# A change to a kernel

A Trainium2 kernel in Tile. Each change is traced through the code before it is run; then its result is given, and at the end why.

## The reference

~~~python
import numpy as np
import jax
import jax.numpy as jnp
def _softmax(x, axis=-1):
    return jax.nn.softmax(x, axis=axis)
def _gelu(x):
    return jax.nn.gelu(x, approximate=True)
def _silu(x):
    return jax.nn.silu(x)
def _sigmoid(x):
    return jax.nn.sigmoid(x)
def _layernorm(x, axis=-1, eps=1e-05):
    m = jnp.mean(x, axis=axis, keepdims=True)
    v = jnp.var(x, axis=axis, keepdims=True)
    return (x - m) / jnp.sqrt(v + eps)
def _scatter_add(tgt, idx, src, axis=0):
    return tgt.at[idx].add(src)
def _segment_sum(src, seg, n):
    return jax.ops.segment_sum(src, seg, n)
kernel_name = 'mk_gnn_ffn_d1_gnn_r8_36d904'
def setup_inputs(seed: int=0):
    np.random.seed(seed)
    _w = jnp.asarray
    def _rec_inputs():
        import jax
        import jax.numpy as jnp
        _gk = jax.random.key(seed)
        x = -0.0002117 + 1 * jax.random.normal(jax.random.fold_in(_gk, 1), (1250, 512), jnp.float32)
        src = jax.random.randint(jax.random.fold_in(_gk, 2), (40000,), 0, 1250, jnp.int32)
        dst = jax.random.randint(jax.random.fold_in(_gk, 3), (40000,), 0, 1250, jnp.int32)
        _o = jnp.argsort(dst, stable=True)
        src = src[_o]
        dst = dst[_o]
        return (x, src, dst)
    x, src, dst = _rec_inputs()
    def _L0_gnn_setup():
        import jax, jax.numpy as jnp
        import numpy as np
        N_NODES = 6250
        N_EDGES = 50000
        IN_DIM = 512
        OUT_DIM = 512
        key = jax.random.key(seed)
        k1, k2, k3, k4 = jax.random.split(key, 4)
        x = jax.random.normal(k1, (N_NODES, IN_DIM), dtype=jnp.float32)
        edge_index = jax.random.randint(k2, (2, N_EDGES), 0, N_NODES, dtype=jnp.int64)
        W = jax.random.normal(k3, (OUT_DIM, IN_DIM), dtype=jnp.float32) / np.sqrt(IN_DIM)
        b = jax.random.normal(k4, (OUT_DIM,), dtype=jnp.float32) * 0.01
        return {'x': x, 'edge_index': edge_index, 'W': W, 'b': b}
    _L0_gnn_all = _L0_gnn_setup()
    _L0_gnn_in = {k: v for k, v in _L0_gnn_all.items() if k in ('W', 'b')}
    del _L0_gnn_all
    def _L0_ffn_setup():
        import jax, jax.numpy as jnp
        import numpy as np
        B, T, D = (4, 1024, 512)
        E, F, CAP = (8, 256, 512)
        key = jax.random.key(seed)
        ks = jax.random.split(key, 6)
        s = 0.02
        return {'x': jax.random.normal(ks[0], (B, T, D), dtype=jnp.float32), 'Wr': jax.random.normal(ks[1], (D, E), dtype=jnp.float32) * s, 'W1': jax.random.normal(ks[2], (E, D, F), dtype=jnp.float32) * s, 'b1': jax.random.normal(ks[3], (E, F), dtype=jnp.float32) * s, 'W2': jax.random.normal(ks[4], (E, F, D), dtype=jnp.float32) * s, 'b2': jax.random.normal(ks[5], (E, D), dtype=jnp.float32) * s}
    _L0_ffn_all = _L0_ffn_setup()
    _L0_ffn_in = {k: v for k, v in _L0_ffn_all.items() if k in ('Wr', 'W1', 'b1', 'W2', 'b2')}
    del _L0_ffn_all
    return {'x': x, 'src': src, 'dst': dst, 'L0_gnn_W': _L0_gnn_in['W'], 'L0_gnn_b': _L0_gnn_in['b'], 'L0_ffn_Wr': _L0_ffn_in['Wr'], 'L0_ffn_W1': _L0_ffn_in['W1'], 'L0_ffn_b1': _L0_ffn_in['b1'], 'L0_ffn_W2': _L0_ffn_in['W2'], 'L0_ffn_b2': _L0_ffn_in['b2']}
def reference(x, src, dst, L0_gnn_W, L0_gnn_b, L0_ffn_Wr, L0_ffn_W1, L0_ffn_b1, L0_ffn_W2, L0_ffn_b2):
    import jax
    import jax.numpy as jnp
    def _L0_gnn_ref(x, edge_index, W, b):
        import jax, jax.numpy as jnp
        import numpy as np
        N_NODES = 6250
        N_EDGES = 50000
        IN_DIM = 512
        OUT_DIM = 512
        n = x.shape[0]
        loops = jnp.arange(n, dtype=edge_index.dtype)
        row = jnp.concatenate([edge_index[0], loops])
        col = jnp.concatenate([edge_index[1], loops])
        deg = jax.ops.segment_sum(jnp.ones(row.shape[0], dtype=x.dtype), row, num_segments=n)
        dis = jax.lax.rsqrt(deg)
        norm = dis[row] * dis[col]
        h = x @ W.T + b
        out = jax.ops.segment_sum(norm[:, None] * h[row], col, num_segments=n)
        return jax.nn.relu(out)
    def _L0_ffn_ref(x, Wr, W1, b1, W2, b2):
        import jax, jax.numpy as jnp
        import numpy as np
        B, T, D = (4, 1024, 512)
        E, F, CAP = (8, 256, 512)
        Bb, Tt, Dd = x.shape
        N = Bb * Tt
        C = min(CAP, N)
        x_flat = x.reshape(N, Dd)
        logits = x_flat @ Wr
        probs = jax.nn.softmax(logits, axis=0)
        vals, idx = jax.lax.top_k(probs.T, C)
        selected = x_flat[idx]
        h = jax.nn.gelu(jnp.einsum('ecd,edf->ecf', selected, W1) + b1[:, None, :], approximate=False)
        out_e = jnp.einsum('ecf,efd->ecd', h, W2) + b2[:, None, :]
        weighted = vals[..., None] * out_e
        output = jnp.zeros_like(x_flat).at[idx.reshape(-1)].add(weighted.reshape(-1, Dd))
        return output.reshape(Bb, Tt, Dd)
    edge_index = jnp.stack([src, dst])
    x = x + _L0_gnn_ref(_layernorm(x, axis=-1), edge_index, L0_gnn_W, L0_gnn_b)
    x = x + _L0_ffn_ref(_layernorm(x, axis=-1)[None], L0_ffn_Wr, L0_ffn_W1, L0_ffn_b1, L0_ffn_W2, L0_ffn_b2)[0]
    return x
_drawn_inputs = setup_inputs
def setup_inputs(seed=0):
    import zlib
    import numpy as np
    out = dict(_drawn_inputs(seed))
    spreads = {}
    factors = {'L0_gnn_b': 8.0,
     'L0_ffn_Wr': 8.0,
     'L0_ffn_W1': 8.0,
     'L0_ffn_b1': 52.506,
     'L0_ffn_W2': 8.0,
     'L0_ffn_b2': 64.0}
    for name, (base, spread) in spreads.items():
        noise = np.random.default_rng([zlib.crc32(name.encode()), seed]).standard_normal(out[name].shape)
        drawn = base * np.exp(spread * noise) if base else spread * noise
        out[name] = jnp.asarray(drawn.astype(out[name].dtype))
    for name, factor in factors.items():
        out[name] = (out[name] * factor).astype(out[name].dtype)
    return out
~~~

## The kernel

This version passes the check below. Parts that the changes do not touch are left out, as marked.

~~~python
from contextlib import ExitStack
import concourse.bass as bass
import concourse.tile as tile
from concourse import mybir
from concourse._compat import with_exitstack
F32 = mybir.dt.float32
F32R = mybir.dt.float32r
F16 = mybir.dt.float16
BF16 = mybir.dt.bfloat16
I32 = mybir.dt.int32
AF = mybir.ActivationFunctionType
ALU = mybir.AluOpType
AX = mybir.AxisListType
PSUM = bass.MemoryType.PSUM
DRAM = bass.MemoryType.DRAM
P = 128
EPS = 1e-5
CAP = 512
# ... lines 19 to 21 left out
BANK = 48
# ... lines 23 to 34 left out
def gnn_expert_choice_kernel(
    ctx: ExitStack,
    tc: tile.TileContext,
    x: bass.AP,
    dst: bass.AP,
    edges: bass.AP,
    gwT: bass.AP,
# ... lines 42 to 47 stand in the diff
    out: bass.AP,
):
    nc = tc.nc
    N, D = x.shape
    (NE,) = dst.shape
    E, F, _ = w2.shape
    NT = -(-N // P)
    NP = NT * P
    KD = D // P
    FJ = F // P
# ... lines 58 to 62 left out
    EC = NE // (ER * ECH)
    assert NSEG <= NG * P and NE == ER * ECH * EC and D == KD * P
    const = ctx.enter_context(tc.tile_pool(name="const", bufs=1))
    X = const.tile([P, NT, D], F32, name="X")
    xt = [X[:, t] for t in range(NT)]
# ... lines 68 to 70 left out
    ident = const.tile([P, P], F32, name="ident")
    id16 = const.tile([P, P], F16, name="id16")
    ones16 = const.tile([P, P], F16, name="ones16")
    eps = const.tile([P, 1], F32, name="eps")
    found = const.tile([P, NG], F32, name="found")
    dis = const.tile([P, NT], F32, name="dis")
    bad = const.tile([P, 1], I32, name="bad")
    deg = const.tile([P, NT], F32, name="deg")
# ... lines 79 to 91 stand in the diff
        nc.vector.bn_aggr(mv, stats)
        rstd = pool.tile([P, 1], F32, tag="rstd", name=f"rstd_{name}")
        nc.scalar.activation(rstd, mv[:, 1:2], AF.Sqrt, bias=eps)
        nc.vector.reciprocal(rstd, rstd)
        nc.vector.tensor_scalar(y, src_tile, mv[:, 0:1], rstd, op0=ALU.subtract, op1=ALU.mult)
# ... lines 97 to 100 left out
    p1 = tc.alloc_tile_pool(name="p1", bufs=1, side="right")
    work = tc.alloc_tile_pool(name="work", bufs=2, side="right")
    p2 = tc.alloc_tile_pool(name="p2", bufs=1, side="right")
    hot = tc.alloc_tile_pool(name="hot", bufs=3, side="right")
    psA = tc.alloc_tile_pool(name="psA", bufs=4, space=PSUM)
    psT = tc.alloc_tile_pool(name="psT", bufs=2, space=PSUM)
    psH = tc.alloc_tile_pool(name="psH", bufs=1, space=PSUM)
# ... lines 108 to 159 left out
    nc.vector.tensor_scalar(ident, diag, 0.0, None, op0=ALU.is_equal)
    nc.vector.tensor_scalar(id16, diag, 0.0, None, op0=ALU.is_equal)
# ... lines 162 to 166 left out
        pw = psH.tile([P, D], F32, tag="ph", name=f"pw{g}")
# ... lines 168 to 171 left out
        less = p2.tile([P, EC], F16, tag="less", name=f"less{g}")
# ... lines 173 to 203 left out
        nc.vector.scalar_tensor_tensor(k, hi, float(SEG), d, op0=ALU.mult, op1=ALU.add)
# ... lines 205 to 221 left out
    def check_found():
# ... lines 223 to 225 left out
        nc.tensor.matmul(pf, ones16, f16, start=True, stop=True)
        tot = work.tile([P, 1], F32, tag="tot", name="tot")
        nc.vector.tensor_reduce(tot, pf, AX.X, ALU.add)
        nc.vector.tensor_scalar(bad, tot, float(NE), None, op0=ALU.not_equal)
# ... lines 230 to 240 left out
    ADDED = ((6, 16),)
# ... lines 242 to 244 left out
    def degree(i, t):
        b0, b1 = ADDED[i]
        junk = work.tile([P, (b1 - b0) * BANK], BF16, tag="junk", name=f"junk{i}_{t}")
        nc.scalar.activation(
            junk, A[:, t, b0 * BANK : b1 * BANK].bitcast(F32), AF.Copy,
            accum_out=degp[:, i, t : t + 1],
# ... lines 251 to 267 left out
    def bank_mm(b):
        pa = psA.tile([P, NT, BANK], F32, tag="pa", name=f"cnt{b}")
# ... lines 270 to 293 left out
        return d0, n, pa
    def bank_out(d0, n, pa):
        nc.scalar.copy(A[:, :, d0 : d0 + n], pa[:, :, :n])
    gwh = p1.tile([P, KD, D], F32R, name="gwh")
# ... lines 298 to 318 stand in the diff
        nc.scalar.activation(y, xt[t], AF.Copy, accum_out=s[:, 0:1])
        nc.scalar.activation(s[:, 1:2], s[:, 0:1], AF.Copy, scale=-1.0 / D)
        nc.scalar.activation(y, xt[t], AF.Square, bias=s[:, 1:2], accum_out=s[:, 2:3])
        nc.scalar.activation(s[:, 2:3], s[:, 2:3], AF.Sqrt, bias=eps, scale=1.0 / D)
# ... lines 323 to 329 left out
        nc.scalar.activation(y, xt[t], AF.Identity, bias=s[:, 2:3], scale=s[:, 3:4])
        yt[t] = y
    def ln_bn(t):
        st = work.tile([P, 6], F32, tag="stats", name=f"st{t}")
# ... lines 334 to 344 left out
    def ln_dve(ts):
        st, mv, rs = {}, {}, {}
        for t in ts:
            st[t] = work.tile([P, 6], F32, tag="stats", name=f"st{t}")
# ... lines 349 to 378 left out
    def h_mm(t):
        ph = psH.tile([P, D], F32, tag="ph", name=f"ph{t}")
# ... lines 381 to 384 left out
        nc.tensor.matmul(ph, u, v, start=False, stop=True)
        phs[t] = ph
    def h_out(t):
        nc.scalar.copy(h[t], phs.pop(t))
    nc.sync.dma_start(gb2, gb[None, :].to_broadcast([BR, D]))
    load_x(nc.gpsimd, 2, 2)
    for k in range(KD):
# ... lines 392 to 404 stand in the diff
    nc.gpsimd.tensor_add(alone, alone, node)
    groups = [(s, s + SPG) for s in range(0, 12 * SPG, SPG)]
    s = 12 * SPG
    while s < NSEG:
        groups.append((s, min(NSEG, s + SPB)))
# ... lines 410 to 460 left out
    rt = tc.alloc_tile_pool(name="rt", bufs=1, side="right")
    wk = tc.alloc_tile_pool(name="wk", bufs=2, side="right")
    wp = tc.alloc_tile_pool(name="wp", bufs=1, side="right")
    zpool = tc.alloc_tile_pool(name="zp", bufs=1, side="right")
    rp = tc.alloc_tile_pool(name="rp", bufs=1, side="right")
    psP = ctx.enter_context(tc.tile_pool(name="psP", bufs=2, space=PSUM))
    psZ = ctx.enter_context(tc.tile_pool(name="psZ", bufs=2, space=PSUM))
    psU = ctx.enter_context(tc.tile_pool(name="psU", bufs=2, space=PSUM))
    psM = ctx.enter_context(tc.tile_pool(name="psM", bufs=2, space=PSUM))
    zh = zpool.tile([P, KD, NP], F32R, name="zh")
    zl = zpool.tile([P, KD, NP], F32R, name="zl")
    WN = KD * F
# ... lines 473 to 476 left out
    ws = {}
    def split_w(pool, e, raw, lo):
        wh = pool.tile([P, 2, WN], F32R, tag="wh", bufs=1, name=f"wh{e}")
        wl = pool.tile([P, 2, WN], F32R, tag="wl", bufs=1, name=f"wl{e}")
        for i in range(2):
            nc.scalar.copy(wh[:, i], raw[:, i])
            lo.tensor_sub(wl[:, i], raw[:, i], wh[:, i].bitcast(F32))
        ws[e] = tuple(
            (w[:, 0].rearrange("p (k f) -> p k f", k=KD), w[:, 1].rearrange("p (j d) -> p j d", j=FJ))
            for w in (wh, wl)
# ... lines 487 to 492 stand in the diff
    nc.sync.dma_start(b1_sb, b1T)
    R = P // E
    wrh = rt.tile([P, KD, E, R], F32R, name="wrh")
    wrl = rt.tile([P, KD, E, R], F32R, name="wrl")
# ... lines 497 to 501 left out
    jj = rt.tile([P, 4], I32, name="jj")
# ... lines 503 to 507 left out
    LEAST, MOST = 2.0**-31, 2.0 - 2.0**-23
    jt = rt.tile([P, len(SHIFTS)], I32, name="jt")
# ... lines 510 to 524 stand in the diff
    b4 = rt.tile([P, D], F32R, name="b4")
    nc.gpsimd.tensor_copy(b4, b4r)
    for b in (1, 3):
        q = slice(b * P // 4, (b + 1) * P // 4)
        nc.gpsimd.tensor_sub(b4[q], b4r[q], b4[q].bitcast(F32))
    v = rt.tile([P, NP], F32, name="v")
# ... lines 531 to 539 stand in the diff
        nc.vector.tensor_add(xt[i], xt[i], r)
        z = zlate[i] if i in zlate else wk.tile([P, D], F32, tag="z", bufs=2, name=f"z{i}")
        normalize(wk, z, xt[i], f"b{i}")
        n = min(P, N - i * P)
        nc.sync.dma_start(out[i * P : i * P + n, :], xt[i][:n])
        nc.sync.dma_start(zd[i * P : (i + 1) * P, :], z)
        return z
    def features(i, z):
        pz = psZ.tile([P, KD, P], F32, tag="pz", name=f"pz{i}")
# ... lines 549 to 553 left out
    def logits(g):
        n0, n = TOK[g]
        pl = psM.tile([P, 512], F32, tag="pm", name=f"pl{g}")
# ... lines 557 to 570 left out
    def slow():
        EW, UN = NE // ER, 8
        sl = tc.alloc_tile_pool(name="sl", bufs=1, side="right")
# ... lines 574 to 587 left out
        def clear(ps):
            nc.tensor.matmul(ps, none, ion[:, : ps.shape[1]], start=True, stop=False, skip_group_check=True)
        pd = psM.tile([P, 512], F32, tag="pm", name="pd")
        clear(pd[:, :NT])
        with tc.For_i(0, EW, UN) as i:
            c = sl.tile([ER, 2, UN], F32, tag="c", bufs=2, name="cd")
            nc.vector.tensor_copy(c, part[:, :2, bass.ds(i, UN)])
            for u in range(UN):
                sh = sl.tile([ER, P], F16, tag="sh", name="shd")
                nc.vector.tensor_scalar(sh, ion[:, :P], c[:, 0, u : u + 1], None, op0=ALU.is_equal)
                th = sl.tile([ER, NT], F16, tag="th", bufs=2, name="thd")
                nc.vector.tensor_scalar(th, ion[:, :NT], c[:, 1, u : u + 1], None, op0=ALU.is_equal)
                nc.tensor.matmul(pd[:, :NT], sh, th, start=False, stop=False, skip_group_check=True)
        ratio = sl.tile([P, NT], F32, name="ratio")
# ... lines 602 to 607 stand in the diff
            nc.vector.tensor_add(u, hh[t].bitcast(F32), hl[t].bitcast(F32))
            nc.vector.tensor_scalar(u, u, ratio[:, t : t + 1], None, op0=ALU.mult)
            nc.scalar.copy(hh[t], u)
            nc.vector.tensor_sub(hl[t], u, hh[t].bitcast(F32))
        for i in range(NT):
# ... lines 613 to 620 left out
            acc.append(psZ.tile([P, 512], F32, tag="pz", name=f"acc{i}_2"))
# ... lines 622 to 641 left out
            pa = psP.tile([P, D], F32, tag="pa", name=f"ps{i}") if i < NT - 1 else last
            for t0 in range(0, NT, 4):
                n = min(4, NT - t0)
                cnt = acc[t0 // 4].rearrange("p (t d) -> p t d", d=P)[:, :n]
# ... lines 646 to 649 left out
                for t in range(n):
                    for m, (a, u) in enumerate(((ah, hh), (ah, hl), (al, hh), (al, hl))):
                        nc.tensor.matmul(
                            pa, a[:, t], u[t0 + t], start=t0 + t + m == 0, stop=t0 + t == NT - 1 and m == 3
                        )
            if i < NT - 1:
                after(i, finish(i, pa))
# ... lines 657 to 662 stand in the diff
                nc.tensor.matmul(pas[i], a, hh[t], start=t == 0, stop=False)
                nc.tensor.matmul(pas[i], a, hl[t], start=False, stop=t == NT - 1)
        with tc.manual_schedule():
# ... lines 666 to 669 left out
            for i in range(2, NT):
                pas.append(psP.tile([P, D], F32, tag="pa", name=f"pa{i}") if i < NT - 1 else last)
# ... lines 672 to 682 left out
    last = psU.tile([P, D], F32, tag="pu", name="last")
    with tc.If(nc.values_load(bad[0:1, 0:1]) > 0) as c:
        slow()
    with c.Else():
        fast()
# ... lines 688 to 694 stand in the diff
    def fetch(e, i):
        raws[e, i] = r = me.tile([P, WN], F32, tag=f"raw{i}", bufs=1, name=f"raw{e}_{i}")
        load_w(nc.sync, r, e, i)
    for i in range(2):
# ... lines 699 to 711 stand in the diff
        f = slice(j * P, (j + 1) * P)
        for m, (w, z) in enumerate(((w1h, a), (w1l, a), (w1h, b))):
            for k in range(KD):
                nc.tensor.matmul(pu[:, :n], w[:, k, f], z[:, k], start=m + k == 0, stop=m == 2 and k == KD - 1)
                yield n
        return pu
    def down(e, a, b, po, js=range(FJ)):
        (_, w2h), (_, w2l) = ws[e]
        for j in js:
            for m, (u, w) in enumerate(((a, w2h), (a, w2l), (b, w2h))):
                nc.tensor.matmul(po, u[:, j], w[:, j], start=m + j == 0, stop=m == 2 and j == FJ - 1)
                yield D
    def activate(e, j, pu, n, h, l, lo, name):
        hf = wk.tile([P, 512], F32, tag="r", name=f"hf{name}")
# ... lines 726 to 749 stand in the diff
    nc.gpsimd.memset(prob[:, N:], 0.0)
    def fill(us):
        cols = us * 2400
        while cols > 0:
            n = next(filler, None)
            if n is None:
                return
            cols -= n
    def run(g, n=None):
        while n != 0:
            try:
                next(g)
            except StopIteration as end:
# ... lines 763 to 775 stand in the diff
        if e + 1 < E:
            fetch(e + 1, i)
        if i == 1:
            ws[e] = tuple(
                (w[:, 0].rearrange("p (k f) -> p k f", k=KD), w[:, 1].rearrange("p (j d) -> p j d", j=FJ))
                for w in (wh, wl)
            )
    n0, n = TOK[2]
    pl = psM.tile([P, 512], F32, tag="pm", name="pl2")
    zts, pzs = {}, {}
    i0, i1 = NT - 2, NT - 1
    def last_turn(i):
        pzs[i] = psZ.tile([P, KD, P], F32, tag="pz", name=f"pz{i}")
# ... lines 789 to 806 left out
    for i in (i0, i1):
        zts[i] = wk.tile([P, KD, P], F32, tag="z", bufs=2, name=f"zt{i}")
    last_turn(i0)
    nc.vector.tensor_copy(zts[i0], pzs[i0])
# ... lines 811 to 818 stand in the diff
    nc.vector.tensor_copy(zts[i1][:, KD // 2 :], pzs[i1][:, KD // 2 :])
    fill(0.3)
# ... lines 821 to 828 stand in the diff
    unit = re.tile([P, 1], I32, name="unit")
# ... lines 830 to 838 stand in the diff
        pt = psZ.tile([P, 4, P], F32, tag="pz", name=f"pt{t0}")
# ... lines 840 to 859 stand in the diff
            if s == WHOLE - 1:
                nc.vector.tensor_scalar(unit, c, 0x7F800000, None, op0=ALU.bitwise_and)
            if s == WHOLE:
                nc.vector.tensor_scalar(units, scales, unit.bitcast(F32), None, op0=ALU.mult)
            nc.vector.scalar_tensor_tensor(d, pj[:, 0:1], float(1 << sh), mark, op0=ALU.mult, op1=ALU.add)
        else:
            u = s - WHOLE - 1
            m = c.bitcast(F32)
# ... lines 868 to 874 stand in the diff
            )
        c = d
        if s == 0:
# ... lines 878 to 899 stand in the diff
    fill(0.4)
    def before(v, name):
        pr = psM.tile([P, 512], F32, tag="pm", name=name)
        pv = pr[:, : E * NT].rearrange("p (e t) -> p e t", e=E)
# ... lines 904 to 919 left out
    fill(0.8)
    left = re.tile([P, E], F32, name="left")
    nc.vector.tensor_scalar(left, pg[:, :E], -1.0, float(CAP), op0=ALU.mult, op1=ALU.add)
    sel = re.tile(TE, F16, name="sel")
# ... lines 924 to 933 stand in the diff
    pr_ = re.tile(TE, I32, name="pr_")
    nc.vector.tensor_scalar(pr_, posi, P - 1, None, op0=ALU.bitwise_and)
    pq = re.tile(TE, I32, name="pq")
    nc.vector.tensor_scalar(pq, posi, 7, None, op0=ALU.logical_shift_right)
    CQ = CAP // P
# ... lines 939 to 942 left out
    row2 = re.tile([P, E, NT, 2], BF16, name="row2")
    q4 = re.tile([P, E, NT, CQ], BF16, name="q4")
    VI, VW = 2, 3
    vals = re.tile([P, E, NT, VI + VW], BF16, name="vals")
# ... lines 947 to 954 stand in the diff
        n = [P, e1 - e0, NT, 2]
        nc.vector.scalar_tensor_tensor(
            row2[:, e0:e1], pr_[:, e0:e1, :, None].to_broadcast(n), 1.0,
            sel[:, e0:e1, :, None].to_broadcast(n), op0=ALU.add, op1=ALU.mult,
        )
        n = [P, e1 - e0, NT, CQ]
        nc.vector.tensor_tensor(
# ... lines 962 to 969 stand in the diff
        nc.vector.tensor_copy(vals[:, :, :, 2], wsel)
        nc.vector.tensor_sub(rest, wsel, vals[:, :, :, 2])
# ... lines 972 to 975 left out
    def place(e, v0, v1):
        n = v1 - v0
        if e not in rhs:
            rhs[e] = me.tile([P, NT, P], BF16, tag="rh", name=f"rh{e}")
            one_hot(rhs[e], iob, row2[:, e], P)
        rv = me.tile([P, NT, CQ, n], BF16, tag="rv", name=f"rv{e}_{v0}")
        nc.vector.tensor_mul(
            rv, q4[:, e, :, :, None].to_broadcast([P, NT, CQ, n]),
            vals[:, e, :, None, v0:v1].to_broadcast([P, NT, CQ, n]),
        )
        rvs[e] = rv, v0, v1
    def placed(e):
        rv, v0, v1 = rvs[e]
        n = v1 - v0
        pi = psM.tile([P, 512], F32, tag="pm", name=f"pi{e}_{v0}")
        for t in range(NT):
            nc.tensor.matmul(
                pi[:, : CQ * n], rhs[e][:, t], rv[:, t].rearrange("p q v -> p (q v)"), start=t == 0, stop=t == NT - 1
            )
        pv = me.tile([P, CQ, n], F32, tag="pv", name=f"pv{e}_{v0}")
        nc.vector.tensor_copy(pv, pi[:, : CQ * n].rearrange("p (q v) -> p q v", v=n))
        if v0 == 0:
            idx[e] = re.tile([P, CQ], I32, name=f"idx{e}")
            nc.vector.scalar_tensor_tensor(idx[e], pv[:, :, 0], float(P), pv[:, :, 1], op0=ALU.mult, op1=ALU.add)
        if v1 == VI + VW:
            a = VI - v0
            wgt[e] = re.tile([P, CQ], F32, name=f"wgt{e}")
            nc.vector.tensor_add(wgt[e], pv[:, :, a + 1], pv[:, :, a + 2])
            nc.vector.tensor_add(wgt[e], wgt[e], pv[:, :, a])
    zg = {}
    def gather(e, qs=range(CQ)):
        for q in qs:
            zg[e, q] = me.tile([P, D], F32, tag="zg", bufs=8, name=f"zg{e}_{q}")
            nc.gpsimd.indirect_dma_start(
# ... lines 1010 to 1030 stand in the diff
            n = min(4, NT - t0)
            pt = psZ.tile([P, 4, P], F32, tag="pz", name=f"pw{t0}")
            for t in range(n):
                nc.tensor.transpose(pt[:, t, :], w4[:, t0 + t].rearrange("p b c -> p (b c)"), ident)
# ... lines 1035 to 1052 stand in the diff
    gs = {}
    def turn(e, q):
        if q == 0:
            gs[e] = tuple(mg.tile([P, KD, CAP], F32R, tag=g, name=f"{g}{e}") for g in ("gh", "gl"))
        gh, gl = gs[e]
        pz = psZ.tile([P, KD, P], F32, tag="pz", name=f"pg{e}_{q}")
        for k in range(KD):
            nc.tensor.transpose(pz[:, k, :], zg[e, q][:, k * P : (k + 1) * P], ident)
# ... lines 1061 to 1096 stand in the diff
            high_w(2, 0)
            place(4, 0, VI + VW)
        else:
# ... lines 1100 to 1102 left out
            for j in range(FJ):
# ... lines 1104 to 1108 left out
                pu = run(g)
                activate(e, j, pu, CAP, eh[:, j], el[:, j], nc.vector, f"{e}_{j}")
                next_turn(2 * j + 1)
            if more:
                high_w(e + 1, 1)
# ... lines 1114 to 1142 stand in the diff
                    low_w(2, 0, nc.vector)
                    high_w(2, 1)
                if q == 1:
                    placed(4)
                if q == 3:
                    low_w(2, 1, nc.vector)
                    weights_t()
# ... lines 1150 to 1162 stand in the diff
    from concourse.bass_utils import run_bass_kernel_spmd
    x, b1 = np.asarray(x), np.asarray(L0_ffn_b1)
    given = {
        "x": x,
        "dst": dst,
        "edges": np.pad(np.stack([src, dst], axis=1), ((0, SEGCAP), (0, 0)), constant_values=-1),
        "gwT": np.asarray(L0_gnn_W).T,
# ... lines 1170 to 1175 stand in the diff
    }
    nc = bacc.Bacc("TRN2", target_bir_lowering=False, num_devices=1)
    arrays, args = {}, []
    for name in _INS:
        a = np.ascontiguousarray(given[name])
        arrays[f"in_{name}"] = a
        args.append(
            nc.dram_tensor(f"in_{name}", a.shape, mybir.dt.from_np(a.dtype), kind="ExternalInput").ap()
        )
    args.append(nc.dram_tensor("out_0", x.shape, F32, kind="ExternalOutput").ap())
# ... lines 1186 to 1189 left out
~~~

## The check

Each version is built for the chip and then run in the instruction-level simulator with its race detector on. The run must end, and the outputs must be finite and agree with the reference within bounds. A version can fail by a data race, a semaphore race, a deadlock, NaN or inf, wrong values, a read of memory that it has not written, or a refusal by the build. The simulator fills memory that was never written with NaN and refuses most reads of bytes that still belong to an earlier tile. Tile gives a tile its slot at its first write; tiles of one tag take their slots in the order in which the code first writes them, while other ready work may be reordered; a deadlock over slots is found when the kernel is built.

## Change 1, to the kernel above

~~~diff
--- before.py
+++ after.py
@@ -42,6 +42,7 @@
     gb: bass.AP,
     wr: bass.AP,
     w1: bass.AP,
+    b1: bass.AP,
     b1T: bass.AP,
     w2: bass.AP,
     b2: bass.AP,
@@ -79,13 +80,14 @@
     b1_sb = const.tile([P, E * FJ], F32, name="b1_sb")
     dram = ctx.enter_context(tc.tile_pool(name="dram", bufs=1, space=DRAM))
     zd = dram.tile([NP, D], F32, name="zd")
+    hd = dram.tile([NP, F], F32, name="hd")
     TAIL = N - (NT - 1) * P
     def load_x(q, t, n=1):
         if t + n == NT:
             q.dma_start(xt[t][:TAIL], x[t * P :, :])
         else:
             q.dma_start(X[:, t : t + n], x[t * P : (t + n) * P, :].rearrange("(u p) d -> p u d", p=P))
-    def normalize(pool, y, src_tile, name):
+    def normalize(pool, y, src_tile, name, eps=eps):
         stats = pool.tile([P, 6], F32, tag="stats", name=f"stats_{name}")
         nc.vector.bn_stats(stats, src_tile)
         mv = pool.tile([P, 2], F32, tag="mv", name=f"mv_{name}")
@@ -298,21 +300,19 @@
     gwl = p1.tile([P, KD, D], F32R, name="gwl")
     BR = 33
     gb2 = p1.tile([BR, D], F32, name="gb2")
-    gbh = p1.tile([BR, D], F32R, name="gbh")
     gbs = p1.tile([BR, D], F32R, name="gbs")
     one2 = p1.tile([BR, P], F32R, name="one2")
     one1 = p1.tile([1, P], F32, name="one1")
     nc.vector.memset(one1, 1.0)
+    def bias_rows(parts, ones, b):
+        nc.gpsimd.tensor_copy(parts, b)
+        nc.gpsimd.tensor_sub(parts[BR - 1 :], b[BR - 1 :], parts[BR - 1 :].bitcast(F32))
+        nc.gpsimd.tensor_scalar(ones, ones16[:BR], 0.0, None, op0=ALU.mult)
+        for r in (0, BR - 1):
+            nc.gpsimd.tensor_copy(ones[r : r + 1], ones16[r : r + 1])
     yt, sp, pp, lns, phs = {}, {}, {}, {}, {}
     def w_low(k):
         nc.gpsimd.tensor_sub(gwl[:, k], gw[:, k], gwh[:, k].bitcast(F32))
-    def b_high():
-        nc.scalar.copy(one2, ones16[:BR])
-        nc.scalar.copy(gbh, gb2)
-    def b_split():
-        nc.gpsimd.tensor_scalar(gbs, gb2, 0.0, None, op0=ALU.mult)
-        nc.gpsimd.tensor_copy(gbs[:1], gb2[:1])
-        nc.gpsimd.tensor_sub(gbs[BR - 1 :], gb2[BR - 1 :], gbh[BR - 1 :].bitcast(F32))
     def ln_stats(t):
         s = work.tile([P, 4], F32, tag="lns", bufs=4, name=f"lns{t}")
         y = work.tile([P, D], F32, tag="y", bufs=4, name=f"y{t}")
@@ -392,13 +392,12 @@
         nc.scalar.copy(gwh[:, k], gw[:, k])
         if k == 1:
             ln_dve((0, 1))
-    b_high()
     for t in range(4, NT - 1, 2):
         load_x(nc.gpsimd, t, min(2, NT - 1 - t))
     load_x(nc.gpsimd, NT - 1)
     for k in range(KD):
         w_low(k)
-    b_split()
+    bias_rows(gbs, one2, gb2)
     nc.gpsimd.iota(node, pattern=[[P, NT]], base=0, channel_multiplier=1, allow_small_or_imprecise_dtypes=True)
     nc.gpsimd.tensor_scalar(alone, node, float(ADDED[0][0] * BANK), None, op0=ALU.is_lt)
     nc.gpsimd.tensor_scalar(node, node, float(ADDED[-1][1] * BANK), None, op0=ALU.is_ge)
@@ -487,6 +486,14 @@
         )
     wr_sb = rt.tile([P, KD, E], F32, name="wr_sb")
     nc.sync.dma_start(wr_sb, wr.rearrange("(k p) e -> p k e", p=P))
+    nc.gpsimd.tensor_scalar(wr_sb, wr_sb, 1.0 / 64, None, op0=ALU.mult)
+    xs = wk.tile([P, D], F32, bufs=1, name="xs")
+    xeps = rt.tile([P, 1], F32, name="xeps")
+    b0r = xs[:BR, :F]
+    nc.sync.dma_start(b0r, b1[0:1, :].to_broadcast([BR, F]))
+    b0s = rt.tile([BR, F], F32R, name="b0s")
+    one0 = rt.tile([BR, P], F32R, name="one0")
+    bias_rows(b0s, one0, b0r)
     raw0 = rp.tile([P, 2, WN], F32, name="raw0")
     for i in range(2):
         load_w(nc.sync, raw0[:, i], 0, i)
@@ -510,15 +517,23 @@
     for s, sh in enumerate(SHIFTS):
         nc.vector.tensor_scalar(jt[:, s : s + 1], jj[:, 1:2], sh, None, op0=ALU.logical_shift_left)
     nc.vector.tensor_scalar(jt[:, 0:1], jt[:, 0:1], BASE, None, op0=ALU.bitwise_or)
-    jf = rt.tile([P, 3], F32, name="jf")
+    jf = rt.tile([P, 5], F32, name="jf")
     nc.vector.tensor_scalar(jf[:, 0:1], jj[:, 1:2], 0.0, None, op0=ALU.is_gt)
     nc.vector.tensor_copy(jf[:, 1:2], jj[:, 2:3])
     nc.vector.tensor_copy(jf[:, 2:3], jj[:, 1:2])
+    nc.vector.tensor_scalar(jf[:, 3:4], jj[:, 1:2], 1.0, None, op0=ALU.add)
+    nc.vector.tensor_scalar(jf[:, 4:5], jj[:, 1:2], 0.0, None, op0=ALU.is_equal)
     iei = rp.tile([P, P], F32, name="iei")
     nc.gpsimd.iota(iei, pattern=[[1, E], [0, R]], base=0, channel_multiplier=0, allow_small_or_imprecise_dtypes=True)
     same = rt.tile([P, P], F16, name="same")
     nc.vector.tensor_scalar(same, iei, jf[:, 1:2], jf[:, 0:1], op0=ALU.is_equal, op1=ALU.mult)
-    b4r = rp.tile([P, D], F32, name="b4r")
+    same1 = rt.tile([P, P], F16, name="same1")
+    nc.vector.tensor_scalar(same1, iei, jf[:, 1:2], None, op0=ALU.is_equal)
+    firsts = rt.tile([P, E], F32, name="firsts")
+    nc.vector.tensor_scalar(firsts, iei[:, ::R], jf[:, 1:2], jf[:, 4:5], op0=ALU.is_equal, op1=ALU.mult)
+    LATE = 2
+    zlate = {NT - LATE: wk.tile([P, D], F32, bufs=1, name="zlate")}
+    b4r = zlate[NT - LATE]
     nc.gpsimd.memset(b4r, 0.0)
     for b in range(4):
         nc.sync.dma_start(b4r[b * P // 4 : b * P // 4 + E], b2)
@@ -531,9 +546,11 @@
     nc.gpsimd.memset(v[:, N:], 4.0)
     TOK = [(0, 512), (512, 512), (1024, N - 1024)]
     mx = rt.tile([P, 5], F32, name="mx")
-    LATE = 2
-    zlate = {NT - LATE: wk.tile([P, D], F32, bufs=1, name="zlate")}
     rp.release()
+    def scale_last(root, eng):
+        r = root[:, NT - 1 : NT]
+        eng.tensor_scalar(xs, xt[NT - 1], r, None, op0=ALU.mult)
+        eng.tensor_scalar(xeps, r, r, EPS, op0=ALU.mult, op1=ALU.mult)
     def finish(i, pa):
         r = wk.tile([P, D], F32, tag="r", name=f"r{i}")
         nc.scalar.activation(r, pa, AF.Relu, scale=dis[:, i : i + 1])
@@ -602,6 +619,7 @@
         nc.vector.tensor_scalar(ratio, pd[:, :NT], 1.0, None, op0=ALU.add)
         nc.scalar.activation(ratio, ratio, AF.Sqrt)
         nc.vector.reciprocal(dis, ratio)
+        scale_last(ratio, nc.vector)
         nc.vector.tensor_mul(ratio, dis, deg)
         for t in range(NT):
             u = wk.tile([P, D], F32, tag="r", name=f"v{t}")
@@ -657,6 +675,7 @@
         sl.release()
     def fast():
         pas = [psP.tile([P, D], F32, tag="pa", name=f"pa{i}") for i in range(2)]
+        scale_last(deg, nc.gpsimd)
         def add_up(i, ts):
             for t in ts:
                 a = A[:, t, i * P : (i + 1) * P]
@@ -688,7 +707,6 @@
     for q in (hh_pool, hpool, adj):
         q.release()
     re = tc.alloc_tile_pool(name="re", bufs=1)
-    dn = tc.alloc_tile_pool(name="dn", bufs=1)
     me = tc.alloc_tile_pool(name="me", bufs=2)
     ctx.enter_context(tc.manual_schedule(engines={nc.tensor.engine, nc.vector.engine, nc.scalar.engine}))
     raws = {}
@@ -699,13 +717,12 @@
         fetch(1, i)
     minus = re.tile([P, P], F16, name="minus")
     nc.gpsimd.tensor_scalar(minus, id16, jf[:, 2:3], -1.0, op0=ALU.mult, op1=ALU.mult)
+    minus1 = re.tile([P, P], F16, name="minus1")
+    nc.gpsimd.tensor_scalar(minus1, id16, jf[:, 3:4], -1.0, op0=ALU.mult, op1=ALU.mult)
     scales = re.tile([P, 3], F32, name="scales")
     for s, sh in enumerate(SHIFTS[-3:]):
         nc.gpsimd.memset(scales[:, s : s + 1], 2.0 ** (sh - 23))
-    hd = tc.alloc_tile_pool(name="hd", bufs=1)
-    hdh = hd.tile([P, FJ, NP], F32R, name="hdh")
-    hdl = hd.tile([P, FJ, NP], F32R, name="hdl")
-    y0 = dn.tile([P, NT, D], F32, name="y0")
+    mo = tc.alloc_tile_pool(name="mo", bufs=2)
     def up(e, j, n, a, b, name):
         (w1h, _), (w1l, _) = ws[e]
         pu = psU.tile([P, 512], F32, tag="pu", name=name)
@@ -726,24 +743,27 @@
         nc.scalar.activation(hf[:, :n], pu[:, :n], AF.Gelu, bias=b1_sb[:, e * FJ + j : e * FJ + j + 1])
         nc.scalar.copy(h, hf[:, :n])
         lo.tensor_sub(l, hf[:, :n], h.bitcast(F32))
-    def dense_up(c):
-        n0, n = ((0, 512), (512, 512), (1024, 256))[c]
-        for j in range(FJ):
-            s = slice(n0, n0 + n)
-            pu = yield from up(0, j, n, zh[:, :, s], zl[:, :, s], f"u0_{c}_{j}")
-            activate(0, j, pu, n, hdh[:, j, s], hdl[:, j, s], nc.gpsimd, f"0_{c}_{j}")
-    def dense_down(t):
-        c = slice(t * P, (t + 1) * P)
-        po = (psU if t % 2 else psP).tile([P, D], F32, tag="pu" if t % 2 else "pa", name=f"o0_{t}")
-        yield from down(0, hdh[:, :, c], hdl[:, :, c], po)
-        nc.scalar.copy(y0[:, t], po)
+    gelus = []
+    def turn_out():
+        if gelus:
+            t, pu = gelus.pop(0)
+            hf = mo.tile([P, F], F32, tag="hf", bufs=3, name=f"hf0_{t}")
+            nc.scalar.activation(hf, pu[:, :F], AF.Gelu)
+            nc.sync.dma_start(hd[t * P : (t + 1) * P, :], hf)
     def dense():
-        yield from dense_up(0)
-        yield from dense_up(1)
-        yield from dense_up(2)
-        nc.scalar.activation(prob[:, :N], v[:, :N], AF.Exp, scale=-64.0, accum_out=tot[:, 0:1])
+        (w1h, _), (w1l, _) = ws[0]
         for t in range(NT):
-            yield from dense_down(t)
+            if len(gelus) > 1:
+                turn_out()
+            c = slice(t * P, (t + 1) * P)
+            pu = psU.tile([P, 512], F32, tag="pu", name=f"u0_{t}")
+            for m, (z, w) in enumerate(((zh, w1h), (zh, w1l), (zl, w1h))):
+                for k in range(KD):
+                    nc.tensor.matmul(pu[:, :F], z[:, k, c], w[:, k], start=m + k == 0, stop=False)
+                    yield F
+            nc.tensor.matmul(pu[:, :F], one0, b0s, start=False, stop=True)
+            gelus.append((t, pu))
+            yield F
     filler = dense()
     prob = re.tile([P, NP], F32, tag="prob", name="prob")
     tot = re.tile([P, 2], F32, name="tot")
@@ -763,13 +783,14 @@
                 return end.value
             n = n and n - 1
     w_parts = {}
-    def high_w(e, i):
+    def high_w(e, i, half=None):
         pool = me if e % 2 else wp
-        if i == 0:
+        if i == 0 and not half:
             w_parts[e] = tuple(
                 pool.tile([P, 2, WN], F32R, tag=g, bufs=1, name=f"{g}{e}") for g in ("wh", "wl")
             )
-        nc.scalar.copy(w_parts[e][0][:, i], raws[e, i])
+        c = slice(None) if half is None else slice(half * WN // 2, (half + 1) * WN // 2)
+        nc.scalar.copy(w_parts[e][0][:, i, c], raws[e, i][:, c])
     def low_w(e, i, eng):
         wh, wl = w_parts[e]
         eng.tensor_sub(wl[:, i], raws[e, i], wh[:, i].bitcast(F32))
@@ -811,8 +832,14 @@
     fill(0.9)
     last_logits(i0)
     zlate[i1] = re.tile([P, D], F32, name="zlast")
-    finish(i1, last)
+    ylast = re.tile([P, D], F32, name="ylast")
+    nc.vector.scalar_tensor_tensor(ylast, last, 0.0, xs, op0=ALU.max, op1=ALU.add)
+    normalize(wk, zlate[i1], ylast, f"b{i1}", xeps)
+    nc.gpsimd.tensor_scalar(xt[i1], ylast, dis[:, i1 : i1 + 1], None, op0=ALU.mult)
+    nc.sync.dma_start(out[i1 * P :, :], xt[i1][:TAIL])
+    nc.sync.dma_start(zd[i1 * P :, :], zlate[i1])
     last_max(i0)
+    turn_out()
     fill(1.4)
     last_turn(i1)
     nc.scalar.copy(zts[i1][:, : KD // 2], pzs[i1][:, : KD // 2])
@@ -821,8 +848,10 @@
     last_logits(i1)
     last_max(i1)
     nc.vector.tensor_reduce(mx[:, 4:5], mx[:, :4], AX.X, ALU.max)
-    nc.vector.tensor_scalar(v[:, n0:N], pl[:, :n], mx[:, 4:5], -1.0 / 64, op0=ALU.subtract, op1=ALU.mult)
-    nc.vector.tensor_scalar(v[:, :n0], v[:, :n0], mx[:, 4:5], -1.0 / 64, op0=ALU.subtract, op1=ALU.mult)
+    SIGNS = 600
+    nc.scalar.activation(v[:, :SIGNS], v[:, :SIGNS], AF.Identity, bias=mx[:, 4:5], scale=-1.0)
+    nc.vector.tensor_scalar(v[:, n0:N], pl[:, :n], mx[:, 4:5], -1.0, op0=ALU.subtract, op1=ALU.mult)
+    nc.vector.tensor_scalar(v[:, SIGNS:n0], v[:, SIGNS:n0], mx[:, 4:5], -1.0, op0=ALU.subtract, op1=ALU.mult)
     fill(1.5)
     cand = [re.tile([P, 1], I32, name=f"cand{i}") for i in range(2)]
     mark = re.tile([P, 1], I32, name="mark")
@@ -830,9 +859,11 @@
     units = re.tile([P, 3], F32, name="units")
     cnt = re.tile([P, 1], F32, name="cnt")
     ok16 = re.tile([P, 1], F16, name="ok16")
-    less = re.tile([P, N], BF16, tag="less", name="less")
+    less = re.tile([P, N - SIGNS], BF16, name="less")
+    sign = re.tile([P, SIGNS], BF16, name="sign")
+    sum_ = re.tile([P, 1], F32, name="sum_")
+    most = re.tile([P, 1], F32, name="most")
     TE = [P, E, NT]
-    probT = re.tile(TE, F32, name="probT")
     vT = re.tile(TE, F32, name="vT")
     def to_tokens(a, aT, t0):
         n = min(4, NT - t0)
@@ -840,20 +871,21 @@
         for t in range(n):
             nc.tensor.transpose(pt[:, t, :], a[:, (t0 + t) * P : (t0 + t + 1) * P], ident)
         nc.scalar.copy(aT[:, :, t0 : t0 + n], pt.rearrange("p t (e r) -> p e t r", r=R)[:, :, :n, 0])
-    def to_end():
-        for t0 in range(0, NT, 4):
-            to_tokens(prob, probT, t0)
     c = jt[:, 0:1]
     S = len(SHIFTS)
     WHOLE = S - 4
     for s, sh in enumerate(SHIFTS):
+        nc.scalar.activation(sign, v[:, :SIGNS], AF.Sign, bias=c.bitcast(F32), scale=-1.0, accum_out=sum_)
         nc.vector.tensor_scalar(
-            less, v[:, :N], c.bitcast(F32), None, op0=ALU.is_lt, op1=ALU.add, accum_out=cnt
-        )
+            less, v[:, SIGNS:N], c.bitcast(F32), None, op0=ALU.is_lt, op1=ALU.add, accum_out=cnt
+        )
+        turn_out()
         pj = psM.tile([P, 512], F32, tag="pm", name=f"pj{s}")
-        nc.tensor.matmul(pj[:, 0:1], minus, ones16[:, 0:1], start=True, stop=False)
-        nc.vector.tensor_scalar(ok16, cnt, float(CAP), None, op0=ALU.is_lt)
-        nc.tensor.matmul(pj[:, 0:1], same, ok16, start=False, stop=True)
+        end = s + 1 == S
+        nc.tensor.matmul(pj[:, 0:1], (minus, minus1)[end], ones16[:, 0:1], start=True, stop=False)
+        nc.vector.tensor_scalar(most, cnt, -2.0, float(2 * CAP - SIGNS), op0=ALU.mult, op1=ALU.add)
+        nc.vector.tensor_tensor(ok16, sum_, most, op=ALU.is_lt)
+        nc.tensor.matmul(pj[:, 0:1], (same, same1)[end], ok16, start=False, stop=True)
         d = cand[s % 2]
         if s <= WHOLE:
             nc.vector.tensor_tensor(mark, c, jt[:, s + 1 : s + 2], op=ALU.bitwise_or)
@@ -868,7 +900,7 @@
             if s + 1 < S:
                 m = mark.bitcast(F32)
                 nc.vector.scalar_tensor_tensor(
-                    m, units[:, u + 1 : u + 2], jf[:, 2:3], c.bitcast(F32), op0=ALU.mult, op1=ALU.add
+                    m, units[:, u + 1 : u + 2], jf[:, 3:4] if s + 2 == S else jf[:, 2:3], c.bitcast(F32), op0=ALU.mult, op1=ALU.add
                 )
             nc.vector.scalar_tensor_tensor(
                 d.bitcast(F32), pj[:, 0:1], units[:, u : u + 1], m, op0=ALU.mult, op1=ALU.add
@@ -878,22 +910,19 @@
             for t0 in range(0, NT, 4):
                 to_tokens(v, vT, t0)
             nc.gpsimd.tensor_scalar(vT, vT, LEAST, MOST, op0=ALU.max, op1=ALU.min)
-            fill(0.9)
+            fill(0.6)
             last_split(i0)
         elif s == 1:
             last_split(i1)
-            high_w(1, 0)
-            fill(1.75)
-        elif s == 2:
-            high_w(1, 1)
-            fill(1.75)
-        elif s == S - 2:
-            low_w(1, 0, nc.gpsimd)
-            fill(1.75)
-        elif s == S - 1:
-            pass
-        else:
-            fill(1.75)
+            fill(1.0)
+        elif s < 4:
+            high_w(1, 0, s - 2)
+            fill(1.0)
+        elif s < S - 1:
+            high_w(1, 1, s - 4)
+            if s == 4:
+                low_w(1, 0, nc.gpsimd)
+            fill(1.0)
     bar = c.bitcast(F32)
     pb = psZ.tile([P, 4, P], F32, tag="pz", name="pb")
     nc.tensor.transpose(pb[:, 0, :], bar.to_broadcast([P, P]), ident)
@@ -924,10 +953,7 @@
     nc.vector.tensor_tensor(sel, pe, left[:, :, None].to_broadcast(TE), op=ALU.is_lt)
     nc.vector.tensor_mul(sel, sel, eq)
     nc.vector.tensor_add(sel, sel, gt)
-    nc.vector.reciprocal(tot[:, 1:2], tot[:, 0:1])
     pos = before(sel, "pos")
-    nc.scalar.activation(prob[:, :N], prob[:, :N], AF.Copy, scale=tot[:, 1:2])
-    nc.scalar.activation(tot[:, 0:1], tot[:, 0:1], AF.Gelu)
     fill(1.5)
     posi = re.tile(TE, I32, name="posi")
     nc.vector.tensor_copy(posi, pos)
@@ -947,8 +973,9 @@
     nc.gpsimd.iota(vals[:, :, :, 0], pattern=[[0, E], [1, NT]], base=0, channel_multiplier=0, allow_small_or_imprecise_dtypes=True)
     nc.gpsimd.iota(vals[:, :, :, 1], pattern=[[0, E], [0, NT]], base=0, channel_multiplier=1, allow_small_or_imprecise_dtypes=True)
     wsel = re.tile(TE, F32, name="wsel")
+    share = re.tile([P, E], F32, name="share")
     rest = re.tile(TE, F32, name="rest")
-    w4 = re.tile([P, NT, 4, P // 4], F32, tag="less", name="w4")
+    w4 = re.tile([P, NT, 4, P // 4], F32, name="w4")
     nc.gpsimd.memset(w4, 0.0)
     idx, wgt, rhs = {}, {}, {}
     def rows(e0, e1):
@@ -962,8 +989,16 @@
             q4[:, e0:e1], pq[:, e0:e1, :, None].to_broadcast(n), io4[:, None, None, :].to_broadcast(n),
             op=ALU.is_equal,
         )
+    def probs():
+        nc.scalar.activation(prob[:, :N], v[:, :N], AF.Exp, scale=-64.0, accum_out=tot[:, 0:1])
+        nc.scalar.activation(tot[:, 1:2], tot[:, 0:1], AF.Gelu)
     def weights():
-        nc.vector.tensor_mul(wsel, probT, sel)
+        nc.vector.reciprocal(tot[:, 1:2], tot[:, 0:1])
+        nc.vector.tensor_scalar(share, firsts, tot[:, 1:2], None, op0=ALU.mult)
+        pt = psZ.tile([P, NT, E], F32, tag="pz", name="pt")
+        for t in range(NT):
+            nc.tensor.matmul(pt[:, t], prob[:, t * P : (t + 1) * P], share, start=True, stop=True)
+        nc.vector.tensor_tensor(wsel, pt.rearrange("p t e -> p e t"), sel, op=ALU.mult)
         nc.scalar.copy(
             w4[:, :, :, :E], wsel.rearrange("p e t -> p t e")[:, :, None, :].to_broadcast([P, NT, 4, E])
         )
@@ -1010,21 +1045,30 @@
                 out=zg[e, q], out_offset=None, in_=zd,
                 in_offset=bass.IndirectOffsetOnAxis(ap=idx[e][:, q : q + 1], axis=0),
             )
-    rows(1, 2)
+    hq = {}
+    def gather_hidden():
+        for q in range(CQ):
+            hq[q] = me.tile([P, F], F32, tag="hq", bufs=CQ, name=f"hq{q}")
+            nc.gpsimd.indirect_dma_start(
+                out=hq[q], out_offset=None, in_=hd,
+                in_offset=bass.IndirectOffsetOnAxis(ap=idx[0][:, q : q + 1], axis=0),
+            )
+    rows(0, 2)
+    place(0, 0, VI)
+    fill(100.0)
+    placed(0)
+    gather_hidden()
+    while gelus:
+        turn_out()
+    probs()
     place(1, 0, VI)
     placed(1)
     gather(1)
-    to_end()
-    fill(1.0)
     rows(2, E)
     weights()
-    place(1, VI, VI + VW)
-    place(2, 0, VI + VW)
-    fill(1.0)
-    placed(1)
-    fill(0.6)
-    placed(2)
-    gather(2)
+    place(0, VI, VI + VW)
+    placed(0)
+    low_w(1, 1, nc.vector)
     wT = re.tile([P, NP], F32R, tag="prob", name="wT")
     def weights_t():
         for t0 in range(0, NT, 4):
@@ -1035,18 +1079,19 @@
             o = wT[:, t0 * P : (t0 + n) * P].rearrange("e (t c) -> e t c", c=P)
             nc.scalar.copy(o, pt[:, :n, :])
             nc.vector.tensor_sub(o[P // 2 :], pt[P // 2 :, :n, :], o[P // 2 :].bitcast(F32))
+    cm = {}
     def common(t):
         pb = psZ.tile([P, D], F32, tag="pz", name=f"pb{t}")
         nc.tensor.matmul(pb, wT[:, t * P : (t + 1) * P], b4, start=True, stop=True)
-        nc.vector.scalar_tensor_tensor(
-            y0[:, t], y0[:, t], wsel[:, 0, t : t + 1], pb, op0=ALU.mult, op1=ALU.add
-        )
-    def add_common(t, n=1):
+        if t % 2 == 0:
+            cm[0] = mg.tile([P, 2, D], F32, tag="cm", name=f"cm{t}")
+        nc.vector.tensor_copy(cm[0][:, t % 2], pb)
+    def add_common(t, n):
         if t + n == NT:
-            nc.gpsimd.dma_start(out[t * P :, :], y0[:TAIL, t], accum_op=ALU.add)
+            nc.gpsimd.dma_start(out[t * P :, :], cm[0][:TAIL, t % 2], accum_op=ALU.add)
         else:
             nc.gpsimd.dma_start(
-                out[t * P : (t + n) * P, :].rearrange("(t p) d -> p t d", p=P), y0[:, t : t + n], accum_op=ALU.add
+                out[t * P : (t + n) * P, :].rearrange("(t p) d -> p t d", p=P), cm[0][:, :n], accum_op=ALU.add
             )
     zpool.release()
     mg = tc.alloc_tile_pool(name="mg", bufs=2, side="right")
@@ -1061,36 +1106,68 @@
         c = slice(q * P, (q + 1) * P)
         nc.scalar.copy(gh[:, :, c], pz)
         nc.vector.tensor_sub(gl[:, :, c], pz, gh[:, :, c].bitcast(F32))
+    hs = {}
+    def turn_hidden(q):
+        if q == 0:
+            hs[0] = tuple(mo.tile([P, FJ, CAP], F32R, tag=g, bufs=1, name=f"{g}0") for g in ("eh", "el"))
+        eh, el = hs[0]
+        pz = psZ.tile([P, FJ, P], F32, tag="pz", name=f"ph{q}")
+        for j in range(FJ):
+            nc.tensor.transpose(pz[:, j, :], hq[q][:, j * P : (j + 1) * P], ident)
+        c = slice(q * P, (q + 1) * P)
+        nc.scalar.copy(eh[:, :, c], pz)
+        nc.vector.tensor_sub(el[:, :, c], pz, eh[:, :, c].bitcast(F32))
+    cs = [slice(q * P, (q + 1) * P) for q in range(CQ)]
+    added = []
+    def add_out(e, q, po):
+        y = mo.tile([P, D], F32, tag="y", bufs=4, name=f"y{e}_{q}")
+        nc.scalar.activation(y, po, AF.Copy, scale=wgt[e][:, q : q + 1])
+        st = nc.gpsimd.indirect_dma_start(
+            out=out, out_offset=bass.IndirectOffsetOnAxis(ap=idx[e][:, q : q + 1], axis=0),
+            in_=y, in_offset=None, compute_op=ALU.add,
+        )
+        if q == 0:
+            added.clear()
+        for o in added:
+            tc.declare_no_dep(st.ins, o.ins, reason="an expert's tokens differ")
+        added.append(st)
+    turn_hidden(0)
+    turn_hidden(1)
+    for q in range(CQ):
+        po = psP.tile([P, D], F32, tag="pa", name=f"o0_{q}")
+        run(down(0, *(h[:, :, cs[q]] for h in hs[0]), po))
+        add_out(0, q, po)
+        if q == 0:
+            place(1, VI, VI + VW)
+        if q < 2:
+            turn_hidden(q + 2)
+        if q == 1:
+            placed(1)
+            place(2, 0, VI + VW)
+        if q > 0:
+            turn(1, q - 1)
+    placed(2)
+    gather(2)
     for e in range(1, E):
-        if e > 1:
-            gh, gl = gs.pop(e)
+        gh, gl = gs.pop(e)
         more = e + 1 < E
         def next_turn(q):
             if more:
                 turn(e + 1, q)
                 if e + 2 < E:
                     gather(e + 2, (q,))
-        if e > 1:
-            eh, el = (mo.tile([P, FJ, CAP], F32R, tag=g, bufs=1, name=f"{g}{e}") for g in ("eh", "el"))
+        eh, el = (mo.tile([P, FJ, CAP], F32R, tag=g, bufs=1, name=f"{g}{e}") for g in ("eh", "el"))
         if e == 1:
+            gs[1] = gh, gl
             H = CAP // 2
-            turn(1, 0)
             place(3, 0, VI + VW)
-            fill(1.0)
-            turn(1, 1)
-            low_w(1, 1, nc.vector)
-            fill(100.0)
-            hd.release()
-            mo = tc.alloc_tile_pool(name="mo", bufs=2)
-            eh, el = (mo.tile([P, FJ, CAP], F32R, tag=g, bufs=1, name=f"{g}{e}") for g in ("eh", "el"))
-            gh, gl = gs[1]
             for b in range(2):
                 s = slice(b * H, (b + 1) * H)
                 for j in range(FJ):
                     pu = run(up(1, j, H, gh[:, :, s], gl[:, :, s], f"u1_{b}_{j}"))
                     activate(1, j, pu, H, eh[:, j, s], el[:, j, s], nc.vector, f"1_{b}_{j}")
-                    if b == 0:
-                        turn(1, 2 + j)
+                    if b == 0 and j == 0:
+                        turn(1, 3)
                 if b == 0:
                     placed(3)
                     gather(3)
@@ -1114,29 +1191,19 @@
             if e + 3 < E:
                 placed(e + 3)
         po = []
-        cs = [slice(q * P, (q + 1) * P) for q in range(CQ)]
         for q in range(3):
             if q == 2:
                 po.append(psM.tile([P, 512], F32, tag="pm", name=f"o{e}_{q}"))
             else:
                 po.append(psP.tile([P, D], F32, tag="pa", name=f"o{e}_{q}"))
             run(down(e, eh[:, :, cs[q]], el[:, :, cs[q]], po[q], (0,)))
-        now = []
         for q in range(CQ):
             if q < 3:
                 run(down(e, eh[:, :, cs[q]], el[:, :, cs[q]], po[q], (1,)))
             else:
                 po.append(psP.tile([P, D], F32, tag="pa", name=f"o{e}_{q}"))
                 run(down(e, eh[:, :, cs[q]], el[:, :, cs[q]], po[q]))
-            y = mo.tile([P, D], F32, tag="y", bufs=4, name=f"y{e}_{q}")
-            nc.scalar.activation(y, po[q], AF.Copy, scale=wgt[e][:, q : q + 1])
-            st = nc.gpsimd.indirect_dma_start(
-                out=out, out_offset=bass.IndirectOffsetOnAxis(ap=idx[e][:, q : q + 1], axis=0),
-                in_=y, in_offset=None, compute_op=ALU.add,
-            )
-            for o in now:
-                tc.declare_no_dep(st.ins, o.ins, reason="an expert's tokens differ")
-            now.append(st)
+            add_out(e, q, po[q])
             if e == 1:
                 turn(2, q)
                 if q == 0:
@@ -1150,13 +1217,17 @@
             t = 4 * (e - 2) + q
             if 0 <= t < NT:
                 common(t)
+                if t == NT - 2:
+                    add_common(t, 1)
+                elif t == NT - 1:
+                    add_common(t, 1)
+                elif t % 2:
+                    add_common(t - 1, 2)
         if e > 1 and more:
             low_w(e + 1, 1, nc.vector)
-        for t, n in {2: ((0, 4),), 3: ((4, 4),), 4: ((8, 1), (9, 1))}.get(e, ()):
-            add_common(t, n)
-    for q in (mg, wp, wk, rt, mo, me, dn, re):
+    for q in (mg, wp, wk, rt, mo, me, re):
         q.release()
-_INS = ["x", "dst", "edges", "gwT", "gb", "wr", "w1", "b1T", "w2", "b2"]
+_INS = ["x", "dst", "edges", "gwT", "gb", "wr", "w1", "b1", "b1T", "w2", "b2"]
 def kernel(x, src, dst, L0_gnn_W, L0_gnn_b, L0_ffn_Wr, L0_ffn_W1, L0_ffn_b1, L0_ffn_W2, L0_ffn_b2):
     import numpy as np
     import concourse.bacc as bacc
@@ -1170,6 +1241,7 @@
         "gb": L0_gnn_b,
         "wr": L0_ffn_Wr,
         "w1": L0_ffn_W1,
+        "b1": b1,
         "b1T": b1.reshape(-1, 128).T,
         "w2": L0_ffn_W2,
         "b2": L0_ffn_b2,
~~~

### Trace

1. The hunks in diff order.
   - Arguments: `b1` is added.
   - `hd` is a DRAM tile [1280,256]. `normalize` takes `eps`.
   - `bias_rows` replaces `b_high` and `b_split`. `gbh` goes.
   - `wr_sb` is scaled by 1/64. `xs`, `xeps`, `b0s` and `one0` are new.
   - `jf` has 5 columns. `same1` and `firsts` are new. `b4r` aliases `zlate[8]`.
   - `scale_last` is called in both branches.
   - Pool `dn` and the SBUF `hd` go; `mo` opens early. `minus1` is new.
   - `dense` becomes token-major, with the list `gelus` and `turn_out` storing to `hd`.
   - `high_w` works by halves. The last tile is finished by `ylast`.
   - The search is split into a `Sign` sum over 600 columns and a count over 650.
   - `probs` and `weights` are rewritten. `gather_hidden`, `turn_hidden`, `add_out` and `cm` are new. `y0` goes.

2. Numbers: N=1250, NT=10, NP=1280, E=8, F=256, KD=4, FJ=2, CQ=4, R=16, TAIL=98.

3. Does `bias_rows` keep both parts? All rows of `parts` receive the rounded b. Row 32 then receives b minus its rounded value. `ones` is zero except on rows 0 and 32, so the product is high plus low. `b0r` is a view of `xs`, filled by the DMA before it is read, and `scale_last` overwrites `xs` only later in the trace. The `u, v` of `h_mm` are chosen in lines left out.

4. Is the last tile's algebra right? `slow` forms `ratio` as a square root and `dis` as its reciprocal, then multiplies `dis` by `deg`, so `deg` is the old root. `ylast` = max(last,0) + x·root, which is the new x times root. Its layernorm with EPS·root² equals that of the new x, and `xt[i1]` is `ylast` times `dis`. `xs` and `xeps` are written in both branches. `scalar_tensor_tensor(ylast, last, 0.0, xs, ...)` has one PSUM input, which VectorE allows.

5. Units: the logits now come out of `wr_sb` already divided by 64, so `op1` multiplies by -1.0 instead of -1/64. The ScalarE part `v[:, :SIGNS]` and the VectorE parts `SIGNS:n0` and `n0:N` cover 0..1250 without overlap. `Exp` with scale -64 is unchanged.

6. Does the split count decide the same test? With A below, B above and q equal in the first 600, `sum_` = A−B = 2A+q−600. `most` = 1024−600−2cnt. The test is 2(A+cnt)+q < 1024. For q=0 or 1 that is A+cnt < 512, as before; q≥2 needs an exact tie at the bar. In the last step candidates sit at base+(r+1)·unit, and `same1` with `minus1` gives base+count·unit. That step is consistent.

7. PSUM slots: `psU` has two. `last` holds one and `u0_0` takes the other. `u0_1` needs `last` free, which the read by `ylast` gives. That read waits for no later matmul. From then on `if len(gelus) > 1: turn_out()` retires one tile before the next is claimed, so at most two are live. No cycle shows.

8. `weights`: `pt` is [128,10,8] fp32, 320 bytes, one bank. Each of the ten matmuls starts and stops alone. The Trainium skill's PSUM page says `first_mm` clears bits and not data, so earlier columns survive. `firsts` is 1 only on the first partition of each expert, and `share` carries the reciprocal. `wT` reuses tag `prob` only after `weights` has read `prob`.

9. Who writes `hd` before it is read? The only writer is `nc.sync.dma_start(hd[t * P : (t + 1) * P, :], hf)` inside `turn_out`. The only reader is `gather_hidden`, with `in_=hd`. In `dense`, each trip does `gelus.append((t, pu))` and a yield; `turn_out` comes only at the top of a trip.
   - Trip 0: `gelus` is empty at the top; u0_0 is appended at the end.
   - Trip 1: one entry or none, so nothing is forced; u0_1 is appended.
   - A middle trip, 5: if entries 3 and 4 are still there, 3 is stored; 5 is appended at the end.
   - Trip 9: at most one older entry remains after its top; 9 is appended at the end. No trip 10 exists to pop it.

10. Could an explicit `turn_out` have stored tile 9 earlier? A tile costs 12·256+256 = 3328 columns, so ten cost 33280, or 13.9 us at 2400 columns per us. The halves `s - 4` for s = 4, 5 imply S = 7. The printed fills up to and through the search are 0.9, 1.4, 0.3, 1.5, 0.6 and five of 1.0, about 9.7 us, or seven tiles. The last `turn_out` of the search comes after these fills. Afterwards come 0.4, 0.8 and 1.5, about 12.4 us in all plus small overshoots; then `fill(100.0)` drains the generator. No printed line between the search and the gather calls `turn_out`. So tile 9 is in `gelus` when `fill(100.0)` returns, and very likely tile 8 too.

11. What follows `fill(100.0)`: `placed(0)`, then `gather_hidden()`, and only then `while gelus: turn_out()`. The gathers are recorded before the stores of the remaining tiles. Tile derives dependencies from the order of the trace: the gather waits for the stores recorded earlier, and the later stores to `hd` see a reader before them and must wait for it. Nothing makes the gather wait for rows 1152..1279. GpSimd is outside the manually scheduled engines, but no dependency puts the gather after these stores; the recorded one points the other way.

12. Are those rows asked for? Expert 0 takes 512 of 1250 tokens, and tile 9 holds 98 real ones, about 40 of them chosen. If tile 8 is pending, about 50 more. The indices in `idx[0]` therefore reach rows of `hd` never written in this run. The simulator holds NaN there. It would pass into `hq`, through the transposes of `turn_hidden` into `eh`, and through `down` and `add_out` into `out`.

13. The remaining places, briefly.
   - `zh` of tiles 8 and 9 is split at s = 0 and 1, when about three to five tiles of `dense` have run.
   - `turn(1, q)` runs for q = 0, 1, 2 in expert 0's loop and for 3 in expert 1's.
   - `rh2` takes the slot of `rh0` after its last use in `placed(0)`.
   - `zpool` is released after `fill(100.0)`.
   - `cm` pairs tiles t−1 and t; tiles 8 and 9 are added singly.
   - `mo`, `me`, `re` are released in stack order. The SBUF total cannot be formed, but y0 (20 KiB) and the two hidden tiles (20 KiB) are gone.

14. Weighing: the arithmetic rewrites hold on paper. The order of `gather_hidden()` and `while gelus: turn_out()` fails on every schedule, because the recorded order fixes it. The expected first failure is a gather of `hd` rows not yet written. NaN is its consequence, so a report of NaN is the near alternative.

Verdict before the run: it reads memory that it has not written, or goes out of bounds (chance of passing: 7 in 100).

### Result

The version produced NaN or inf.

~~~text
NonfiniteError: hd_74 has 26112 nan elements, 79.6875% of the runs that the gather moves
~~~

## Why change 1 failed

Another version passed the same check. Against the failing version:

~~~diff
--- before.py
+++ after.py
@@ -1056,10 +1056,10 @@
     rows(0, 2)
     place(0, 0, VI)
     fill(100.0)
+    while gelus:
+        turn_out()
     placed(0)
     gather_hidden()
-    while gelus:
-        turn_out()
     probs()
     place(1, 0, VI)
     placed(1)
~~~

`gather_hidden()` is recorded before `while gelus: turn_out()`. The only store to `hd` is in `turn_out`; the only reader is the gather's `in_=hd`. In `dense` each trip pops only if `len(gelus) > 1` and then appends, so after `fill(100.0)` at most two tiles wait, and the last two are 8 and 9.

The arithmetic agrees: 26112/0.796875 = 32768 = 128·256, one gather of 128 rows; 26112/256 = 102 of them NaN. Tile 9 has only 98 real tokens and one expert's tokens differ, so tile 8 was unstored too: 226 candidate rows. The gather is likely the last, q = 3, if slots follow token order.

The deciding rule is Tile's: dependencies are taken in trace order, so a store recorded after its reader orders itself behind that reader. The message shows rows still unwritten at the gather. The repair moves the two draining lines above `placed(0)`, so all stores precede the gathers; it cures the fault. On a chip the gather would take whatever HBM held in those rows, hence wrong output (not run). The kernel before the change keeps these values in SBUF, in `hdh` and `hdl`, and has no such DRAM buffer.

The trace in hindsight. The forecast failure, its place and its cause were right; the verdict's class was not, since the run reported NaN, which step 14 had named only as the near alternative. Steps 9 to 11 decided it. Recounted: ten tiles of 3328 columns are 33280, 13.9 us; the printed fills ask for 12.4 us, 29760 columns, just short of nine tiles, and since each fill rounds up to whole steps of 256 columns they take 124 steps at 13 per tile, about nine and a half tiles.

Step 12 is false in "It would pass into `hq`": the run ended at the gather, on `hd_74`, before any transpose.

Step 10 left open whether tile 8 was still pending ("very likely"); 102 NaN rows against 98 tokens in tile 9 settle that it was. Its S = 7 is inferred from the halves, since `SHIFTS` is left out. No second fault was named; the repaired version, which differs only in the move, passed.

To carry over. When results kept in SBUF become a DRAM buffer filled by a deferred queue, run the queue to its last trip and check that every pending store is traced before the first gather from that buffer.
